# A change to a kernel

A Trainium2 kernel in Tile. Each change is traced through the code before it is run; then its result is given, and at the end why.

## The inputs

From the reference program:

~~~python
kernel_name = 'mk_prb_d1_jaxref_r2_cbaa89'
_drawn_inputs = setup_inputs
def setup_inputs(seed: int=0):
    np.random.seed(seed)
    _w = jnp.asarray
    def _L0_attn_setup():
        import jax, jax.numpy as jnp
        import numpy as np
        import math
        D_MODEL = 512
        NUM_HEADS = 16
        D_HEAD = D_MODEL // NUM_HEADS
        N_FREQ = D_HEAD // 2 + 1
        COMPRESSION_RATIO = 0.5
        def _spectral_filter(t, mask):
            tf = jnp.fft.rfft(t, axis=-1)
            tf = tf * mask
            return jnp.fft.irfft(tf, n=t.shape[-1], axis=-1).astype(t.dtype)
        key = jax.random.key(seed)
        k_x, k_qkv, k_out, k_b, k_m = jax.random.split(key, 5)
        B, S = (2, 1024)
        x = jax.random.normal(k_x, (B, S, D_MODEL), dtype=jnp.float32)
        w_qkv = jax.random.normal(k_qkv, (D_MODEL, 3 * D_MODEL), dtype=jnp.float32) / math.sqrt(D_MODEL)
        w_out = jax.random.normal(k_out, (D_MODEL, D_MODEL), dtype=jnp.float32) / math.sqrt(D_MODEL)
        b_out = jax.random.normal(k_b, (D_MODEL,), dtype=jnp.float32) * 0.01
        init_logit = math.log(COMPRESSION_RATIO / (1.0 - COMPRESSION_RATIO))
        mask_logits = init_logit + 0.1 * jax.random.normal(k_m, (N_FREQ,), dtype=jnp.float32)
        return {'x': x, 'w_qkv': w_qkv, 'w_out': w_out, 'b_out': b_out, 'mask_logits': mask_logits}
    _L0_attn_in = _L0_attn_setup()
    def _L0_ffn_setup():
        import jax, jax.numpy as jnp
        import numpy as np
        EXPERT_NUM = 8
        CAPACITY = 100
        key = jax.random.key(seed)
        k1, k2, k3 = jax.random.split(key, 3)
        B, S, H, E = (8, 1024, 512, EXPERT_NUM)
        x = jax.random.normal(k1, (B, S, H), dtype=jnp.float32)
        w_gate = jax.random.normal(k2, (H, E), dtype=jnp.float32) * 0.02
        w_expert = jax.random.normal(k3, (H, H), dtype=jnp.float32) * 0.02
        b_expert = jnp.zeros((H,), dtype=jnp.float32)
        return {'x': x, 'w_gate': w_gate, 'w_expert': w_expert, 'b_expert': b_expert}
    _L0_ffn_in = _L0_ffn_setup()
    _d = {'L0_attn_x': _L0_attn_in['x'], 'L0_attn_w_qkv': _L0_attn_in['w_qkv'], 'L0_attn_w_out': _L0_attn_in['w_out'], 'L0_attn_b_out': _L0_attn_in['b_out'], 'L0_attn_mask_logits': _L0_attn_in['mask_logits'], 'L0_ffn_w_gate': _L0_ffn_in['w_gate'], 'L0_ffn_w_expert': _L0_ffn_in['w_expert'], 'L0_ffn_b_expert': _L0_ffn_in['b_expert']}
    _x0 = _d['L0_attn_x']
    _d['L0_attn_x'] = jax.random.normal(jax.random.fold_in(jax.random.key(seed), 1), (4, 2048, 512), dtype=_x0.dtype)
    del _x0
    return _d
def setup_inputs(seed=0):
    import zlib
    import numpy as np
    out = dict(_drawn_inputs(seed))
    spreads = {'L0_ffn_b_expert': (0.0, 0.8)}
    factors = {'L0_attn_b_out': 6.026, 'L0_attn_mask_logits': 49.429, 'L0_ffn_w_gate': 6.028}
    for name, (base, spread) in spreads.items():
        noise = np.random.default_rng([zlib.crc32(name.encode()), seed]).standard_normal(out[name].shape)
        drawn = base * np.exp(spread * noise) if base else spread * noise
        out[name] = jnp.asarray(drawn.astype(out[name].dtype))
    for name, factor in factors.items():
        out[name] = (out[name] * factor).astype(out[name].dtype)
    return out
~~~

## The kernel

This version passes the check below.

~~~python
import itertools
import math
from contextlib import ExitStack
from types import SimpleNamespace
import numpy as np
import concourse.bass as bass
import concourse.tile as tile
from concourse import mybir
from concourse._compat import with_exitstack
F32 = mybir.dt.float32
BF16 = mybir.dt.bfloat16
I32 = mybir.dt.int32
AF = mybir.ActivationFunctionType
ALU = mybir.AluOpType
AX = mybir.AxisListType
PSUM = bass.MemoryType.PSUM
DRAM = bass.MemoryType.DRAM
B, S, DM = 4, 2048, 512
H, DH = 16, 32
NF = DH // 2 + 1
E, CAP = 8, 100
P = 128
NT = S // P
NR = DM // P
HG = P // DH
NG = H // HG
QB = 512
NQ = S // QB
TQ = QB // P
SLOTS = E * CAP
ST = -(-SLOTS // P)
NTAB = 4
FAR = 1 << 20
EPS = 1e-5
SCALE = 1.0 / math.sqrt(DH)
WIN = 2
NW = NT // WIN
MAX_AHEAD = 40
def shape_constants():
    d = np.arange(DH)
    angle = 2.0 * np.pi * np.outer(np.arange(NF), d) / DH
    waves = np.concatenate([np.cos(angle), np.sin(angle)])
    waves[[NF, 2 * NF - 1]] = 0.0
    weight = np.full(NF, 2.0 / DH)
    weight[[0, NF - 1]] = 1.0 / DH
    weighted = waves * np.concatenate([weight, weight])[:, None]
    freq = np.stack([np.tile(weighted, (1, P // DH)), np.tile(waves, (1, P // DH))], axis=1)
    i = np.arange(P)
    eye = np.eye(P)
    upto = i[:, None] <= i[None, :]
    same_head = i[:, None] // DH == i[None, :] // DH
    square = np.stack([eye, upto, same_head], axis=1)
    falling = np.broadcast_to(E - np.arange(E), (P, E))
    token = np.arange(NT)[None, :] * P + i[:, None]
    return {
        "c_freq": freq.astype(np.float32),
        "c_square": square.astype(np.float32),
        "c_falling": np.ascontiguousarray(falling, dtype=np.float32),
        "c_token": token.astype(np.float32),
    }
class InOrder:
    def __init__(self, tc, engine):
        self.tc, self.engine = tc, engine
    def __getattr__(self, name):
        act = getattr(self.engine, name)
        def pinned(*args, **kwargs):
            before = len(self.tc.nc.cur_bb.bb.instructions)
            done = act(*args, **kwargs)
            if "dma_start" in name:
                every = self.tc.nc.cur_bb.bb.instructions
                mine = [i for i in every[before:] if i.engine == done.ins.engine and i is not done.ins]
                last = next(i for i in reversed(every[:before]) if i.engine == done.ins.engine)
                for ins in mine:
                    self.tc.add_manual_dep(
                        ins,
                        last.name,
                        mybir.DependencyInfo(mybir.DependencyClass.NoSync, mybir.DependencyReason.DATA),
                        reason="in order",
                    )
                    last = ins
            return self.tc.keep_in_program_order(done)
        return pinned
@with_exitstack
def attention_and_top1_experts(ctx: ExitStack, tc: tile.TileContext, a: dict, out: bass.AP):
    nc = tc.nc
    x = a["L0_attn_x"].rearrange("b (g t p) d -> b g p t d", t=TQ, p=P)
    o = out.rearrange("b (g t p) d -> b g p t d", t=TQ, p=P)
    w_qkv = a["L0_attn_w_qkv"].rearrange("(r p) n -> p r n", p=P)
    const = ctx.enter_context(tc.tile_pool(name="const", bufs=1))
    rows = a["L0_attn_x"].rearrange("b s d -> (b s) d")
    out_rows = out.rearrange("b s d -> (b s) d")
    dram1 = ctx.enter_context(tc.tile_pool(name="dram1", bufs=1, space=DRAM))
    scratch = ctx.enter_context(tc.tile_pool(name="scratch", bufs=2, space=DRAM))
    psum = ctx.enter_context(tc.tile_pool(name="psum", bufs=1, space=PSUM))
    array = psum.tile([P, 8, QB], F32, name="array")
    turns = itertools.cycle(range(8))
    def bank():
        return array[:, next(turns), :]
    def joined(i, j):
        if j == i + 1:
            return [(slice(0, 2), array[:, i : i + 2, :])]
        return [(slice(0, 1), array[:, i : i + 1, :]), (slice(1, 2), array[:, j : j + 1, :])]
    freq = const.tile([2 * NF, 2, P], F32, name="freq")
    nc.scalar.dma_start(out=freq, in_=a["c_freq"])
    square = const.tile([P, 3, P], F32, name="square")
    nc.scalar.dma_start(out=square, in_=a["c_square"])
    ident, upto, same_head = (square[:, j, :] for j in range(3))
    falling = const.tile([P, E], F32, name="falling")
    nc.scalar.dma_start(out=falling, in_=a["c_falling"])
    token = const.tile([P, NT], F32, name="token")
    nc.scalar.dma_start(out=token, in_=a["c_token"])
    mask = const.tile([2 * NF, 1], F32, name="mask")
    logit_col = a["L0_attn_mask_logits"].rearrange("(f o) -> f o", o=1)
    nc.scalar.dma_start(out=mask[0:NF], in_=logit_col)
    nc.scalar.dma_start(out=mask[NF : 2 * NF], in_=logit_col)
    ones = const.tile([P, P], F32, name="ones")
    nc.gpsimd.memset(ones, 1.0)
    ones_b = const.tile([P, P], BF16, name="ones_b")
    nc.gpsimd.memset(ones_b, 1.0)
    eps = const.tile([P, 1], F32, name="eps")
    nc.gpsimd.memset(eps, EPS)
    carry = const.tile([P, E], F32, name="carry")
    nc.gpsimd.memset(carry, 0.0)
    seq = ctx.enter_context(tc.tile_pool(name="seq", bufs=1))
    qkv = ctx.enter_context(tc.tile_pool(name="qkv", bufs=2))
    weights = ctx.enter_context(tc.tile_pool(name="weights", bufs=2))
    chunks = ctx.enter_context(tc.tile_pool(name="chunks", bufs=2))
    probs_pool = ctx.enter_context(tc.tile_pool(name="probs", bufs=2))
    work = ctx.enter_context(tc.tile_pool(name="work", bufs=2))
    small = ctx.enter_context(tc.tile_pool(name="small", bufs=1))
    def chunk(name):
        tag, bufs = ("y", 1) if name == "y" else ("xs", None)
        return chunks.tile([P, TQ, DM], F32, tag=tag, name=name, bufs=bufs)
    def probs(odd):
        name = "odd" if odd else "even"
        return probs_pool.tile([P, 2, 2, QB], F32, tag=name, name=name, bufs=2 if odd else 3)
    wd = [dram1.tile([P, NR, 3, P], F32, name=f"wd{c}") for c in range(NG)]
    raw = {}
    for s in range(2):
        for g in range(NR // 2):
            if g == 0:
                both = probs(s == 1)
            raw[s, g] = both[:, g]
            nc.scalar.dma_start(out=raw[s, g], in_=w_qkv[:, 2 * g : 2 * g + 2, s * DM : (s + 1) * DM])
    for c in range(NG):
        cols = slice(2 * DM + c * P, 2 * DM + (c + 1) * P)
        nc.scalar.dma_start(out=wd[c][:, :, 2, :], in_=w_qkv[:, :, cols])
    nc.scalar.activation(mask, mask, AF.Sigmoid)
    masked = work.tile([P, DM], F32, tag="num", name="masked")[0 : 2 * NF, 0:P]
    nc.vector.tensor_scalar(masked, freq[:, 0, :], mask[:, 0:1], None, ALU.mult)
    pf = bank()[:, 0:P]
    nc.tensor.matmul(pf, lhsT=masked, rhs=freq[:, 1, :], start=True, stop=True)
    filt = work.tile([P, DM], F32, tag="den", name="filt", bufs=1)[:, 0:P]
    nc.vector.tensor_tensor(filt, pf, same_head, ALU.mult)
    on = SimpleNamespace(tensor=nc.tensor, vector=nc.vector, scalar=nc.scalar, gpsimd=nc.gpsimd)
    def filter_weights(c):
        for s in range(2):
            pt, pw = bank(), bank()
            for r in range(NR):
                on.tensor.transpose(
                    pt[:, r * P : (r + 1) * P], raw[s, r // 2][:, r % 2, c * P : (c + 1) * P], ident
                )
            if s == 0:
                both = probs(c == 1)
            wt = both[:, s]
            on.scalar.copy(wt[:, 0, :], pt)
            for r in range(NR):
                at = slice(r * P, (r + 1) * P)
                on.tensor.matmul(pw[:, at], lhsT=wt[:, 0, at], rhs=filt, start=True, stop=True)
            on.scalar.copy(wt[:, 1, :], pw)
            nc.sync.dma_start(out=wd[c][:, :, s, :], in_=wt[:, 1, :].rearrange("p (r n) -> p r n", r=NR))
    xnT = seq.tile([P, NR, S], F32, name="xnT")
    def token_stage(b):
        stats = small.tile([P, NT, 6], F32, name="stats")
        mv = small.tile([P, NT, 2], F32, name="mv")
        rstd = small.tile([P, NT], F32, name="rstd")
        shift = small.tile([P, NT], F32, name="shift")
        held = {}
        def load(n, name="xs"):
            held[n] = chunk(name)
            nc.sync.dma_start(out=held[n], in_=x[b, n])
        def measure(i):
            on.vector.bn_stats(stats[:, i, :], held[i // TQ][:, i % TQ, :])
            on.vector.bn_aggr(mv[:, i, :], stats[:, i, :])
        def bias(i):
            row = held[i // TQ][:, i % TQ, :]
            on.gpsimd.tensor_tensor(row, row, b_out, ALU.add)
        def first_sums(n):
            nc.sync.dma_start(out=o[b, n], in_=held[n])
        def scale(first=0, last=NT):
            at = slice(first, last)
            on.scalar.activation(rstd[:, at], mv[:, at, 1], AF.Sqrt, bias=eps[:, 0:1])
            on.vector.reciprocal(rstd[:, at], rstd[:, at])
            on.gpsimd.tensor_tensor(shift[:, at], mv[:, at, 0], rstd[:, at], ALU.mult)
            on.gpsimd.tensor_scalar(shift[:, at], shift[:, at], -1.0, None, ALU.mult)
        def normalize(i):
            xn = held[i // TQ][:, i % TQ, :]
            on.scalar.activation(xn, xn, AF.Identity, bias=shift[:, i : i + 1], scale=rstd[:, i : i + 1])
        def turn(i):
            for j in (i, i + 1):
                px = bank()
                xn = held[j // TQ][:, j % TQ, :]
                for r in range(NR):
                    on.tensor.transpose(px[:, r * P : (r + 1) * P], xn[:, r * P : (r + 1) * P], ident)
                on.scalar.copy(xnT[:, :, j * P : (j + 1) * P], px.rearrange("p (r n) -> p r n", r=NR))
        logits = small.tile([P, NT, E], F32, name="logits")
        def score(n):
            if n > 0:
                pg = bank()
                for t in range(TQ):
                    on.tensor.transpose(
                        pg[:, t * E : (t + 1) * E], held["byx"][0:E, t * P : (t + 1) * P], ident[0:E, 0:E]
                    )
                on.vector.tensor_copy(
                    logits[:, (n - 1) * TQ : n * TQ, :], pg[:, 0 : TQ * E].rearrange("p (t e) -> p t e", e=E)
                )
            if n < NQ:
                pg = bank()
                for r in range(NR):
                    on.tensor.matmul(
                        pg[0:E, :],
                        lhsT=w_gate[:, r, :],
                        rhs=xnT[:, r, n * QB : (n + 1) * QB],
                        start=(r == 0),
                        stop=(r == NR - 1),
                    )
                held["byx"] = work.tile([P, QB], F32, tag="byx", name="byx", bufs=1)
                on.scalar.copy(held["byx"][0:E, :], pg[0:E, :])
        full = [P, NT, E]
        probs = small.tile(full, F32, name="probs")
        gate = small.tile([P, NT], F32, name="gate")
        first = small.tile([P, NT], F32, name="first")
        top = small.tile([P, NT], F32, name="top")
        total = small.tile([P, NT], F32, name="total")
        slot = small.tile([P, NT], I32, name="slot")
        entry = small.tile([P, NT, 2], F32, name="entry")
        chosen = small.tile(full, F32, name="chosen")
        placed = small.tile(full, F32, name="placed")
        count = small.tile([P, NT], F32, name="count")
        over = small.tile([P, NT], F32, name="over")
        def wide(row):
            return row.unsqueeze(2).to_broadcast(full)
        def below_top():
            on.vector.reduce_max(top, logits, axis=AX.X)
            on.gpsimd.tensor_tensor(probs, logits, wide(top), ALU.subtract)
            on.scalar.activation(probs, probs, AF.Exp)
        def divide():
            on.vector.reduce_sum(total, probs, axis=AX.X)
            on.vector.reciprocal(total, total)
            on.gpsimd.tensor_tensor(probs, probs, wide(total), ALU.mult)
        def best():
            on.vector.reduce_max(gate, probs, axis=AX.X)
            on.vector.tensor_tensor(chosen, probs, wide(gate), ALU.is_equal)
        def ranked():
            on.gpsimd.tensor_tensor(chosen, chosen, falling.unsqueeze(1).to_broadcast(full), ALU.mult)
        def first_best():
            on.vector.reduce_max(first, chosen, axis=AX.X)
            on.vector.tensor_tensor(chosen, chosen, wide(first), ALU.is_equal)
        def place():
            pp = bank()[:, 0 : NT * E]
            on.tensor.matmul(pp, lhsT=upto, rhs=chosen.rearrange("p i e -> p (i e)"), start=True, stop=False)
            before = carry.unsqueeze(1).to_broadcast(full)
            on.tensor.matmul(pp.rearrange("p (i e) -> p i e", e=E), lhsT=ones, rhs=before, start=False, stop=False)
            for i in range(NT - 1):
                later = NT - 1 - i
                on.tensor.matmul(
                    pp[:, (i + 1) * E :].rearrange("p (i e) -> p i e", e=E),
                    lhsT=ones,
                    rhs=chosen[:, i : i + 1, :].to_broadcast([P, later, E]),
                    start=False,
                    stop=(later == 1),
                )
            on.vector.tensor_tensor(placed, pp.rearrange("p (i e) -> p i e", e=E), chosen, ALU.mult)
        def carry_on():
            here = small.tile([P, E], F32, name="here")
            on.vector.reduce_sum(here, chosen.rearrange("p i e -> p e i"), axis=AX.X)
            on.gpsimd.tensor_tensor(carry, carry, here, ALU.add)
        def locate():
            on.vector.reduce_sum(count, placed, axis=AX.X)
            on.gpsimd.tensor_scalar(over, count, float(CAP), float(FAR), ALU.is_gt, ALU.mult)
            on.gpsimd.tensor_tensor(count, count, over, ALU.add)
        def note():
            on.gpsimd.tensor_scalar(over, first, -float(CAP), float(SLOTS - 1), ALU.mult, ALU.add)
            on.gpsimd.tensor_tensor(count, count, over, ALU.add)
            on.gpsimd.tensor_copy(slot, count)
            on.gpsimd.tensor_scalar(entry[:, :, 0], token, float(b * S), None, ALU.add)
            on.gpsimd.tensor_copy(entry[:, :, 1], gate)
        def enter(i):
            on.gpsimd.indirect_dma_start(
                tables[i % NTAB],
                bass.IndirectOffsetOnAxis(ap=slot[:, i : i + 1], axis=0),
                entry[:, i, :],
                None,
                bounds_check=SLOTS - 1,
                oob_is_err=False,
            )
        route = [lambda n=n: score(n) for n in range(NQ + 1)]
        route += [below_top, divide, best, ranked, first_best, place, carry_on, locate, note]
        route += [lambda i=i: enter(i) for i in range(NT)]
        return load, measure, scale, normalize, turn, route, bias, first_sums
    qs, ks, vs = {}, {}, {}
    wg, wo = {}, {}
    def load_qkv_weights(k):
        wg[k] = weights.tile([P, NR, 3, P], F32, name="wg")
        nc.sync.dma_start(out=wg[k], in_=wd[k % NG])
    def load_out_weights(k):
        c = k % NG
        wo[k] = weights.tile([P, DM], F32, name="wo")
        nc.sync.dma_start(out=wo[k], in_=a["L0_attn_w_out"][c * P : (c + 1) * P, :])
    def columns(out, lhsT, rhs, **flags):
        for h in range(HG):
            at = slice(DH * h, DH * (h + 1))
            on.tensor.matmul(out[at], lhsT=lhsT[:, at], rhs=rhs, **flags)
    def query_key(k, n, s):
        cols = slice(n * QB, (n + 1) * QB)
        pq = bank()
        for r in range(NR):
            columns(pq, wg[k][:, r, s, :], xnT[:, r, cols], start=(r == 0), stop=(r == NR - 1))
        if s == 0:
            qs[k, n] = qkv.tile([P, QB], F32, tag="q", name="q", bufs=5)
            on.scalar.copy(qs[k, n], pq)
        else:
            if n == 0:
                ks[k] = qkv.tile([P, S], F32, tag="k", name="k")
            on.scalar.copy(ks[k][:, cols], pq)
    def value(k, n):
        if n == 0:
            vs[k] = qkv.tile([P, NT, P], F32, tag="v", name="v")
        pv = bank()
        for t in range(TQ):
            i = n * TQ + t
            tok = slice(t * P, (t + 1) * P)
            for r in range(NR):
                columns(
                    pv[:, tok],
                    xnT[:, r, i * P : (i + 1) * P],
                    wg[k][:, r, 2, :],
                    start=(r == 0),
                    stop=(r == NR - 1),
                )
        on.scalar.copy(vs[k][:, n * TQ : (n + 1) * TQ, :], pv.rearrange("p (t d) -> p t d", t=TQ))
    def projections(k):
        order = [(query_key, 0, 1), (query_key, 0, 0)]
        order += [(query_key, n, 1) for n in range(1, NQ)] + [(query_key, 1, 0)]
        order += [(value, n) for n in range(NQ)] + [(query_key, n, 0) for n in range(2, NQ)]
        return [lambda f=f, at=at: f(k, *at) for f, *at in order]
    stream = [
        (k, n, m, t, u)
        for k in range(B * NG)
        for n in range(NQ)
        for m in range(NQ)
        for t in range(TQ)
        for u in (1, 0)
    ]
    parts, negms = {}, {}
    full_blocks = []
    def max_matmuls(item, half):
        k, n, m, t, u = item
        for h in range(2):
            at = DH * (2 * u + h)
            on.tensor.matmul(
                array[:, half[h], :],
                lhsT=qs[k, n][at : at + DH, t * P : (t + 1) * P],
                rhs=ks[k][at : at + DH, m * QB : (m + 1) * QB],
                start=True,
                stop=True,
            )
    def max_reduce(item, half):
        k, n, m, t, u = item
        if (k, n) not in parts:
            parts[k, n] = small.tile([P, HG, TQ, NQ], F32, name="part", bufs=2)
        for heads, scored in joined(*half):
            part = parts[k, n][:, 2 * u : 2 * u + 2, t, m]
            on.vector.reduce_max(part[:, heads], scored, axis=AX.X)
        if (m, t, u) == (NQ - 1, TQ - 1, 0):
            full_blocks.append((k, n))
    negs = {}
    def max_negate(k, n):
        negs[k, n] = small.tile([P, HG * TQ], F32, name="neg")
        part = parts.pop((k, n)).rearrange("p h t m -> p (h t) m")
        on.vector.tensor_reduce(negs[k, n], part, AX.X, ALU.max, negate=True)
    def max_close(k, n):
        pn = bank()[0 : HG * TQ, 0:P]
        on.tensor.matmul(pn, lhsT=negs.pop((k, n)), rhs=ident, start=True, stop=True)
        rest = small.tile([HG * TQ, P], F32, name="rest")
        row = small.tile([HG * TQ, 3, P], BF16, name="row", bufs=2)
        on.scalar.copy(rest, pn)
        on.gpsimd.tensor_copy(row[:, 0, :], rest)
        for i in (1, 2):
            on.gpsimd.tensor_tensor(rest, rest, row[:, i - 1, :], ALU.subtract)
            on.gpsimd.tensor_copy(row[:, i, :], rest)
        negms[k, n] = qkv.tile([P, QB], BF16, tag="negm", name="negm", bufs=3)
        for i in range(3):
            nc.sync.dma_start(out=negms[k, n][i::DH, :], in_=row[:, i, :])
    taken = {}
    def expert_steps():
        def begin():
            w_exp = chunk("w_exp")
            nc.sync.dma_start(out=w_exp, in_=a["L0_ffn_w_expert"].rearrange("(r p) n -> p r n", p=P))
            b_exp = work.tile([P, DM], F32, tag="b_exp", name="b_exp", bufs=1)
            nc.sync.dma_start(out=b_exp, in_=a["L0_ffn_b_expert"].partition_broadcast(P))
            entries = small.tile([P, NTAB, ST, 2], F32, name="entries")
            for i, table in enumerate(tables):
                nc.sync.dma_start(out=entries[:, i], in_=table.rearrange("(t p) c -> p t c", p=P))
            entry = small.tile([P, ST, 2], F32, name="entry1")
            for i, op in enumerate((ALU.min, ALU.max)):
                on.vector.tensor_reduce(
                    entry[:, :, i], entries[:, :, :, i].rearrange("p n t -> p t n"), AX.X, op
                )
            who = small.tile([P, ST], I32, name="who")
            on.vector.tensor_copy(who, entry[:, :, 0])
            xg = [chunk("xg"), small.tile([P, ST - TQ, DM], F32, name="xg1")]
            for half in xg:
                on.gpsimd.memset(half, 0.0)
            mv = small.tile([P, ST, 2], F32, name="mv1")
            index = [bass.IndirectOffsetOnAxis(ap=who[:, i : i + 1], axis=0) for i in range(ST)]
            bound = {"bounds_check": B * S - 1, "oob_is_err": False}
            taken.update(mv=mv, w_exp=w_exp, b_exp=b_exp, entry=entry, index=index, bound=bound, xg=xg)
        def row(i):
            return taken["xg"][i // TQ][:, i % TQ, :]
        def fetch(i):
            on.gpsimd.indirect_dma_start(row(i), None, rows, taken["index"][i], **taken["bound"])
        def measure(i):
            stats = small.tile([P, 6], F32, name="stats1")
            on.vector.bn_stats(stats, row(i))
            on.vector.bn_aggr(taken["mv"][:, i, :], stats)
        def scale():
            rstd = small.tile([P, ST], F32, name="rstd1")
            on.scalar.activation(rstd, taken["mv"][:, :, 1], AF.Sqrt, bias=eps[:, 0:1])
            on.vector.reciprocal(rstd, rstd)
            shift = small.tile([P, ST], F32, name="shift1")
            on.gpsimd.tensor_tensor(shift, taken["mv"][:, :, 0], rstd, ALU.mult)
            on.gpsimd.tensor_scalar(shift, shift, -1.0, None, ALU.mult)
            taken.update(rstd=rstd, shift=shift)
        def expert(i):
            if i >= 2:
                at = slice(i - 2, i - 1)
                pe = bank()
                for r in range(NR):
                    on.tensor.matmul(
                        pe,
                        lhsT=taken["xt"][:, r * P : (r + 1) * P],
                        rhs=taken["w_exp"][:, r, :],
                        start=(r == 0),
                        stop=(r == NR - 1),
                    )
                on.vector.tensor_tensor(row(i - 2), pe, taken["b_exp"], ALU.add)
            if 1 <= i <= ST:
                px = bank()
                for r in range(NR):
                    on.tensor.transpose(px[:, r * P : (r + 1) * P], row(i - 1)[:, r * P : (r + 1) * P], ident)
                taken["xt"] = work.tile([P, QB], F32, tag="byx", name="xt", bufs=1)
                on.scalar.copy(taken["xt"], px)
            if i >= 2:
                on.scalar.activation(row(i - 2), row(i - 2), AF.Copy, scale=taken["entry"][:, at, 1])
            if i < ST:
                at = slice(i, i + 1)
                on.scalar.activation(
                    row(i), row(i), AF.Identity, bias=taken["shift"][:, at], scale=taken["rstd"][:, at]
                )
        return begin, fetch, measure, scale, expert
    def gather_row(i):
        taken["sum"] = work.tile([P, DM], F32, tag="byx", name="yg", bufs=1)
        on.gpsimd.indirect_dma_start(taken["sum"], None, out_rows, taken["index"][i], **taken["bound"])
    def add_row(i):
        row = taken["xg"][i // TQ][:, i % TQ, :]
        on.gpsimd.tensor_tensor(row, row, taken["sum"], ALU.add)
    def scatter_row(i):
        row = taken["xg"][i // TQ][:, i % TQ, :]
        on.gpsimd.indirect_dma_start(out_rows, taken["index"][i], row, None, **taken["bound"])
    def scores(k, n, j, u, half):
        for h in range(2):
            at = DH * (2 * u + h)
            on.tensor.matmul(
                half[h],
                lhsT=ks[k][at : at + DH, j * P : (j + 1) * P],
                rhs=qs[k, n][at : at + DH, :],
                start=False,
                stop=True,
            )
    def shift(k, n, u, half):
        for h in range(2):
            at = DH * (2 * u + h)
            on.tensor.matmul(
                half[h],
                lhsT=ones_b[at : at + 3, :],
                rhs=negms[k, n][at : at + 3, :],
                start=True,
                stop=False,
            )
    def four_heads(out, weights, pr, **flags):
        for h in range(HG):
            at = slice(DH * h, DH * (h + 1))
            on.tensor.matmul(out[at], lhsT=weights(at), rhs=pr[:, h // 2, h % 2, :], **flags)
    def products(k, n, j, tile, num):
        po = bank()
        four_heads(po, lambda at: vs[k][:, j, at], tile, start=True, stop=True)
        if j == 0:
            on.scalar.copy(num, po)
        else:
            on.vector.tensor_tensor(num, num, po, ALU.add)
    def row_sums(tiles):
        pf = bank()
        for tile in tiles:
            four_heads(pf, lambda at: ones[:, 0:DH], tile, start=tile is tiles[0], stop=tile is tiles[-1])
        return pf
    def project(k, ot, t):
        pj = bank()
        columns(pj, ot[:, t * P : (t + 1) * P], wo[k], start=True, stop=True)
        return pj
    def close_steps(k, n, num, acc):
        b = k // NG
        held = {}
        def fold():
            den = work.tile([P, QB], F32, tag="den", name="den", bufs=1)
            on.scalar.copy(den, row_sums([acc]))
            held["sums"] = scratch.tile([HG, QB], F32, name="sums")
            nc.sync.dma_start(out=held["sums"], in_=den[0::DH, :])
        def fetch():
            held["few"] = small.tile([P, HG * QB // P], F32, name="few", bufs=2)
            nc.sync.dma_start(out=held["few"], in_=held["sums"].rearrange("h (c e) -> (h c) e", e=HG * QB // P))
        def invert():
            on.vector.reciprocal(held["few"], held["few"])
            held["inverse"] = scratch.tile([HG, QB], F32, name="inverse")
            nc.sync.dma_start(
                out=held["inverse"].rearrange("h (c e) -> (h c) e", e=HG * QB // P), in_=held["few"]
            )
        def spread():
            held["factor"] = work.tile([P, QB], F32, tag="factor", name="factor", bufs=1)
            for h in range(HG):
                nc.sync.dma_start(
                    out=held["factor"][DH * h : DH * (h + 1)], in_=held["inverse"][h].partition_broadcast(DH)
                )
        def divide():
            held["ot"] = work.tile([P, QB], F32, tag="ot", name="ot")
            on.gpsimd.tensor_tensor(held["ot"], num, held["factor"], ALU.mult)
        def result(t):
            if t == 0:
                held["y"] = chunk("y")
            on.scalar.copy(held["y"][:, t, :], project(k, held["ot"], t))
        def add():
            on.gpsimd.dma_start(out=o[b, n], in_=held["y"], accum_op=ALU.add)
        steps = [(2, fold), (3, fetch), (4, invert), (5, spread), (6, divide)]
        return steps + [(7, result, 0), (7, result, 1), (8, result, 2), (8, result, 3), (9, add)]
    def close_last(k, n, num, tiles, y):
        b = k // NG
        pf = row_sums(tiles)
        ot = work.tile([P, QB], F32, tag="ot", name="ot")
        den = work.tile([P, QB], F32, tag="den", name="den", bufs=1)
        for t in range(TQ):
            cols = slice(t * P, (t + 1) * P)
            on.vector.reciprocal(den[:, cols], pf[:, cols])
            on.gpsimd.tensor_tensor(ot[:, cols], num[:, cols], den[:, cols], ALU.mult)
        for t in range(TQ):
            on.vector.tensor_tensor(y[:, t, :], y[:, t, :], project(k, ot, t), ALU.add)
            if t % 2 == 1:
                nc.sync.dma_start(out=o[b, n, :, t - 1 : t + 1, :], in_=y[:, t - 1 : t + 1, :])
    load, measure, scale, normalize, turn, first_route, first_bias, first_sums = token_stage(0)
    for n in range(NQ):
        tiles = range(n * TQ, (n + 1) * TQ)
        load(n, "y" if n == 2 else "xs")
        for i in tiles:
            measure(i)
        scale(tiles[0], tiles[-1] + 1)
        for i in tiles:
            normalize(i)
            if i % 2 == 1:
                turn(i - 1)
        if n == 0:
            filter_weights(0)
            load_qkv_weights(0)
    w_gate = const.tile([P, NR, E], F32, name="w_gate")
    nc.scalar.dma_start(out=w_gate, in_=a["L0_ffn_w_gate"].rearrange("(r p) e -> p r e", p=P))
    b_out = const.tile([P, DM], F32, name="b_out")
    nc.scalar.dma_start(out=b_out, in_=a["L0_attn_b_out"].partition_broadcast(P))
    tables = [dram1.tile([ST * P, 2], F32, name=f"table{i}") for i in range(NTAB)]
    nobody = const.tile([P, ST, 2], F32, name="nobody")
    nc.gpsimd.memset(nobody, 0.0)
    nc.gpsimd.memset(nobody[:, :, 0], float(FAR))
    for table in tables:
        nc.sync.dma_start(out=table.rearrange("(t p) c -> p t c", p=P), in_=nobody)
    load_out_weights(0)
    first_projections = projections(0)
    for step in first_projections[:2]:
        step()
    ahead, first_projections = first_projections[2:7], first_projections[7:]
    on.tensor, on.vector, on.scalar, on.gpsimd = (
        InOrder(tc, engine) for engine in (nc.tensor, nc.vector, nc.scalar, nc.gpsimd)
    )
    closing = {}
    for i, item in enumerate(stream[:MAX_AHEAD]):
        if i % 4 == 0 and ahead:
            ahead.pop(0)()
        if i % 10 == 9 and i < 30:
            filter_weights(i // 10 + 1)
        if i == 30:
            early = small.tile([P, 1], F32, name="early")
            on.scalar.activation(early, eps, AF.Exp)
        half = next(turns), next(turns)
        max_matmuls(item, half)
        max_reduce(item, half)
        while full_blocks:
            closing[i + 2] = full_blocks.pop(0)
            max_negate(*closing[i + 2])
        if i in closing:
            max_close(*closing[i])
    load_qkv_weights(1)
    GW = NQ * NW
    agenda = [[] for _ in range(B * NG * GW + 2 * NW)]
    def at(window, step, *args):
        agenda[window].append(lambda: step(*args))
    stage = {}
    def begin_stage(b):
        stage["all"] = token_stage(b)
    def in_stage(which, *args):
        stage["all"][which](*args)
    def follow_route(i):
        stage["all"][5][i]()
    def place_experts(start):
        begin, fetch, measure, scale, expert = expert_steps()
        first = start + 18
        at(first, begin)
        for i in range(ST):
            at(first + 1 + i, fetch, i)
            at(first + 3 + i, measure, i)
        at(first + 11, scale)
        for i in range(ST + 2):
            at(first + 12 + i, expert, i)
        for i in range(ST):
            free = start + GW + i * NW + 10
            for step in (gather_row, add_row, scatter_row):
                at(free, step, i)
                free += 1
    def plan(k):
        b, c = divmod(k, NG)
        start = k * GW
        if k == 0:
            for i, step in enumerate(first_projections):
                at(i, step)
            for i, step in enumerate(first_route):
                at(NW + i, step)
            for n in range(NQ):
                at(1 + 4 * n, load, n)
                for i in range(TQ):
                    at(3 + 4 * n + i // 2, first_bias, n * TQ + i)
                at(5 + 4 * n, first_sums, n)
        if k == (B - 1) * NG:
            place_experts(start)
        if k + 1 == B * NG:
            return
        at(start + GW // 2, load_out_weights, k + 1)
        if k + 2 < B * NG:
            at(start + GW // 2, load_qkv_weights, k + 2)
        first, last = len(first_projections) if k == 0 else 0, GW - 1
        if c == NG - 2 and b + 1 < B:
            at(start + 10, begin_stage, b + 1)
            for n in range(NQ):
                at(start + 11 + 4 * n, in_stage, 0, n)
                at(start + 18 + 4 * n, in_stage, 7, n)
            for i in range(NT):
                at(start + 13 + i, in_stage, 1, i)
                at(start + 14 + i, in_stage, 6, i)
            at(start + GW - 2, in_stage, 2)
            at(start + GW - 2, in_stage, 0, 0)
            at(start + GW - 1, in_stage, 0, 1)
        elif c == NG - 1:
            for n in (2, 3):
                at(start + 2 * n - 1, in_stage, 0, n)
            for i in range(NT):
                at(start + i // 2 + i // 8, in_stage, 3, i)
                if i % 2 == 1:
                    at(start + i // 2 + i // 8 + 1, in_stage, 4, i - 1)
            for i in range(len(first_route)):
                at(start + 10 + i, follow_route, i)
            first, last = 10, GW
        steps = projections(k + 1)
        for i, step in enumerate(steps):
            at(start + first + (last - first) * i // len(steps), step)
    def pair(first, second):
        on.gpsimd.dma_start(out=first, in_=second, accum_op=ALU.add)
    def add_to(acc, tile):
        for u in range(2):
            on.gpsimd.tensor_tensor(acc[:, u], acc[:, u], tile[:, u], ALU.add)
    pairs, adds = {}, {}
    left = None
    window = 0
    maxima = stream[MAX_AHEAD:]
    for k in range(B * NG):
        plan(k)
        for n in range(NQ):
            num = work.tile([P, QB], F32, tag="num", name="num")
            acc = probs_pool.tile([P, 2, 2, QB], F32, tag="acc", name="acc")
            tiles = {0: acc}
            for w in range(NW):
                even, odd = w * WIN, w * WIN + 1
                if window in pairs:
                    pair(*pairs.pop(window))
                if window in adds:
                    add_to(*adds.pop(window))
                here = agenda[window]
                cut = (len(here) + 1) // 2
                for j in (even, odd):
                    if j > 0:
                        tiles[j] = probs(j == odd)
                    for u in range(2):
                        half = bank(), bank()
                        mate = maxima.pop(0) if maxima else None
                        shift(k, n, u, half)
                        if mate:
                            mh = next(turns), next(turns)
                            max_matmuls(mate, mh)
                        scores(k, n, j, u, half)
                        for h in range(2):
                            on.scalar.activation(tiles[j][:, u, h, :], half[h], AF.Exp, scale=SCALE)
                        if mate:
                            max_reduce(mate, mh)
                    while full_blocks:
                        block = full_blocks.pop(0)
                        max_negate(*block)
                        at(window + 1, max_close, *block)
                    if left:
                        products(*left)
                    left = k, n, j, tiles[j], num
                    for step in here[:cut] if j == even else here[cut:]:
                        step()
                last = (k, n) == (B * NG - 1, NQ - 1)
                if not last or w < NW - 1:
                    pairs[window + 1] = tiles[even], tiles[odd]
                    if 0 < w and not (last and w == NW - 2):
                        adds[window + 2] = acc, tiles[even]
                if last and w == NW - 2:
                    y = chunk("xs")
                    nc.sync.dma_start(out=y, in_=o[B - 1, n])
                window += 1
            if not last:
                for after, *step in close_steps(k, n, num, acc):
                    at(window + after, *step)
    products(*left)
    for step in agenda[window]:
        step()
    close_last(k, n, num, [acc, *(tiles[j] for j in (NT - 4, NT - 2, NT - 1))], y)
    for steps in agenda[window + 1 :]:
        for step in steps:
            step()
_INS = [
    "L0_attn_x",
    "L0_attn_w_qkv",
    "L0_attn_w_out",
    "L0_attn_b_out",
    "L0_attn_mask_logits",
    "L0_ffn_w_gate",
    "L0_ffn_w_expert",
    "L0_ffn_b_expert",
]
def kernel(**inputs):
    import concourse.bacc as bacc
    from concourse.bass_utils import run_bass_kernel_spmd
    nc = bacc.Bacc("TRN2", target_bir_lowering=False, num_devices=1)
    host = {n: np.ascontiguousarray(inputs[n]) for n in _INS}
    host.update(shape_constants())
    arrays, args = {}, {}
    for name, value in host.items():
        arrays[f"in_{name}_dram"] = value
        args[name] = nc.dram_tensor(
            f"in_{name}_dram", value.shape, mybir.dt.from_np(value.dtype), kind="ExternalInput"
        ).ap()
    out = nc.dram_tensor("out_0_dram", (B, S, DM), F32, kind="ExternalOutput").ap()
    with tile.TileContext(nc) as tc:
        attention_and_top1_experts(tc, args, out)
    r = run_bass_kernel_spmd(nc, [arrays], core_ids=[0])
    return r.results[0]["out_0_dram"]
~~~

## The check

Each version is built for the chip and then run in the instruction-level simulator with its race detector on. The run must end, and the outputs must be finite and agree with the reference within bounds. A version can fail by a data race, a semaphore race, a deadlock, NaN or inf, wrong values, a read of memory that it has not written, or a refusal by the build. The simulator fills memory that was never written with NaN and refuses most reads of bytes that still belong to an earlier tile. Tile gives a tile its slot at its first write; tiles of one tag take their slots in the order in which the code first writes them, while other ready work may be reordered; a deadlock over slots is found when the kernel is built.

## Change 1, to the kernel above

~~~diff
--- before.py
+++ after.py
@@ -125,7 +125,7 @@
     qkv = ctx.enter_context(tc.tile_pool(name="qkv", bufs=2))
     weights = ctx.enter_context(tc.tile_pool(name="weights", bufs=2))
     chunks = ctx.enter_context(tc.tile_pool(name="chunks", bufs=2))
-    probs_pool = ctx.enter_context(tc.tile_pool(name="probs", bufs=2))
+    probs_pool = ctx.enter_context(tc.tile_pool(name="probs", bufs=3))
     work = ctx.enter_context(tc.tile_pool(name="work", bufs=2))
     small = ctx.enter_context(tc.tile_pool(name="small", bufs=1))
     def chunk(name):
@@ -133,7 +133,7 @@
         return chunks.tile([P, TQ, DM], F32, tag=tag, name=name, bufs=bufs)
     def probs(odd):
         name = "odd" if odd else "even"
-        return probs_pool.tile([P, 2, 2, QB], F32, tag=name, name=name, bufs=2 if odd else 3)
+        return probs_pool.tile([P, 2, 2, QB], F32, tag=name, name=name, bufs=3 if odd else 5)
     wd = [dram1.tile([P, NR, 3, P], F32, name=f"wd{c}") for c in range(NG)]
     raw = {}
     for s in range(2):
@@ -240,6 +240,10 @@
         over = small.tile([P, NT], F32, name="over")
         def wide(row):
             return row.unsqueeze(2).to_broadcast(full)
+        def in_array(of):
+            copy = bank()[:, 0 : NT * E].rearrange("p (i e) -> p i e", e=E)
+            on.scalar.copy(copy, of)
+            return copy
         def below_top():
             on.vector.reduce_max(top, logits, axis=AX.X)
             on.gpsimd.tensor_tensor(probs, logits, wide(top), ALU.subtract)
@@ -250,12 +254,12 @@
             on.gpsimd.tensor_tensor(probs, probs, wide(total), ALU.mult)
         def best():
             on.vector.reduce_max(gate, probs, axis=AX.X)
-            on.vector.tensor_tensor(chosen, probs, wide(gate), ALU.is_equal)
+            on.vector.tensor_tensor(chosen, in_array(probs), wide(gate), ALU.is_equal)
         def ranked():
             on.gpsimd.tensor_tensor(chosen, chosen, falling.unsqueeze(1).to_broadcast(full), ALU.mult)
         def first_best():
             on.vector.reduce_max(first, chosen, axis=AX.X)
-            on.vector.tensor_tensor(chosen, chosen, wide(first), ALU.is_equal)
+            on.vector.tensor_tensor(chosen, in_array(chosen), wide(first), ALU.is_equal)
         def place():
             pp = bank()[:, 0 : NT * E]
             on.tensor.matmul(pp, lhsT=upto, rhs=chosen.rearrange("p i e -> p (i e)"), start=True, stop=False)
@@ -301,7 +305,7 @@
     qs, ks, vs = {}, {}, {}
     wg, wo = {}, {}
     def load_qkv_weights(k):
-        wg[k] = weights.tile([P, NR, 3, P], F32, name="wg")
+        wg[k] = weights.tile([P, NR, 3, P], F32, name="wg", bufs=1)
         nc.sync.dma_start(out=wg[k], in_=wd[k % NG])
     def load_out_weights(k):
         c = k % NG
@@ -532,7 +536,7 @@
                     out=held["factor"][DH * h : DH * (h + 1)], in_=held["inverse"][h].partition_broadcast(DH)
                 )
         def divide():
-            held["ot"] = work.tile([P, QB], F32, tag="ot", name="ot")
+            held["ot"] = work.tile([P, QB], F32, tag="ot", name="ot", bufs=1)
             on.gpsimd.tensor_tensor(held["ot"], num, held["factor"], ALU.mult)
         def result(t):
             if t == 0:
@@ -540,12 +544,12 @@
             on.scalar.copy(held["y"][:, t, :], project(k, held["ot"], t))
         def add():
             on.gpsimd.dma_start(out=o[b, n], in_=held["y"], accum_op=ALU.add)
-        steps = [(2, fold), (3, fetch), (4, invert), (5, spread), (6, divide)]
-        return steps + [(7, result, 0), (7, result, 1), (8, result, 2), (8, result, 3), (9, add)]
+        steps = [(2, fold), (3, fetch), (4, invert), (5, spread), (7, divide)]
+        return steps + [(8, result, 0), (8, result, 1), (9, result, 2), (9, result, 3), (10, add)]
     def close_last(k, n, num, tiles, y):
         b = k // NG
         pf = row_sums(tiles)
-        ot = work.tile([P, QB], F32, tag="ot", name="ot")
+        ot = work.tile([P, QB], F32, tag="factor", name="ot", bufs=1)
         den = work.tile([P, QB], F32, tag="den", name="den", bufs=1)
         for t in range(TQ):
             cols = slice(t * P, (t + 1) * P)
@@ -604,7 +608,6 @@
             max_negate(*closing[i + 2])
         if i in closing:
             max_close(*closing[i])
-    load_qkv_weights(1)
     GW = NQ * NW
     agenda = [[] for _ in range(B * NG * GW + 2 * NW)]
     def at(window, step, *args):
@@ -627,7 +630,7 @@
         for i in range(ST + 2):
             at(first + 12 + i, expert, i)
         for i in range(ST):
-            free = start + GW + i * NW + 10
+            free = start + GW + i * NW + 11
             for step in (gather_row, add_row, scatter_row):
                 at(free, step, i)
                 free += 1
@@ -650,8 +653,10 @@
             return
         at(start + GW // 2, load_out_weights, k + 1)
         if k + 2 < B * NG:
-            at(start + GW // 2, load_qkv_weights, k + 2)
-        first, last = len(first_projections) if k == 0 else 0, GW - 1
+            at(start + GW - 1, load_qkv_weights, k + 2)
+        if k == 0:
+            at(len(first_projections), load_qkv_weights, 1)
+        first, last = len(first_projections) + 2 if k == 0 else 0, GW - 1
         if c == NG - 2 and b + 1 < B:
             at(start + 10, begin_stage, b + 1)
             for n in range(NQ):
@@ -672,15 +677,15 @@
                     at(start + i // 2 + i // 8 + 1, in_stage, 4, i - 1)
             for i in range(len(first_route)):
                 at(start + 10 + i, follow_route, i)
-            first, last = 10, GW
+            first, last = 10, GW - 1
         steps = projections(k + 1)
         for i, step in enumerate(steps):
             at(start + first + (last - first) * i // len(steps), step)
     def pair(first, second):
         on.gpsimd.dma_start(out=first, in_=second, accum_op=ALU.add)
-    def add_to(acc, tile):
+    def add_to(tile, sum_before):
         for u in range(2):
-            on.gpsimd.tensor_tensor(acc[:, u], acc[:, u], tile[:, u], ALU.add)
+            on.gpsimd.tensor_tensor(tile[:, u], tile[:, u], sum_before[:, u], ALU.add)
     pairs, adds = {}, {}
     left = None
     window = 0
@@ -689,8 +694,7 @@
         plan(k)
         for n in range(NQ):
             num = work.tile([P, QB], F32, tag="num", name="num")
-            acc = probs_pool.tile([P, 2, 2, QB], F32, tag="acc", name="acc")
-            tiles = {0: acc}
+            tiles = {}
             for w in range(NW):
                 even, odd = w * WIN, w * WIN + 1
                 if window in pairs:
@@ -700,8 +704,7 @@
                 here = agenda[window]
                 cut = (len(here) + 1) // 2
                 for j in (even, odd):
-                    if j > 0:
-                        tiles[j] = probs(j == odd)
+                    tiles[j] = probs(j == odd)
                     for u in range(2):
                         half = bank(), bank()
                         mate = maxima.pop(0) if maxima else None
@@ -727,18 +730,18 @@
                 if not last or w < NW - 1:
                     pairs[window + 1] = tiles[even], tiles[odd]
                     if 0 < w and not (last and w == NW - 2):
-                        adds[window + 2] = acc, tiles[even]
+                        adds[window + 2] = tiles[even], tiles[even - WIN]
                 if last and w == NW - 2:
                     y = chunk("xs")
                     nc.sync.dma_start(out=y, in_=o[B - 1, n])
                 window += 1
             if not last:
-                for after, *step in close_steps(k, n, num, acc):
+                for after, *step in close_steps(k, n, num, tiles[NT - WIN]):
                     at(window + after, *step)
     products(*left)
     for step in agenda[window]:
         step()
-    close_last(k, n, num, [acc, *(tiles[j] for j in (NT - 4, NT - 2, NT - 1))], y)
+    close_last(k, n, num, [tiles[j] for j in (NT - 6, NT - 4, NT - 2, NT - 1)], y)
     for steps in agenda[window + 1 :]:
         for step in steps:
             step()
~~~

### Trace

1. Hunks in order.
 - `probs_pool` default `bufs` 2→3; tag `even` 3→5, tag `odd` 2→3; each tile is 4·512·4 = 8192 B per partition.
 - New `in_array`: a ScalarE copy into `bank()[:, 0:128]`, used by `best` and `first_best`.
 - `wg` gets `bufs=1` (6144 B per slot).
 - `ot` in `divide` gets `bufs=1` (2048 B); `divide`, `result`, `add` move one window later.
 - `ot` of `close_last` takes tag `factor`.
 - `load_qkv_weights(1)` moves to window 5 of k=0; the load for k+2 moves from `GW // 2` to `GW - 1`.
 - Scatter windows move from +10 to +11.
 - Projection ranges: k=0 starts two windows later; the `NG - 1` case ends at `GW - 1`.
 - `acc` disappears: `add_to` now adds the earlier even tile's sum into the later one; `fold` and `close_last` take even tiles.

2. Space. Before: even 24576, odd 16384, acc 16384, total 57344 B. After: 40960 + 24576 = 65536 B, plus 8192. `wg` gives back 6144 and `ot` 2048, together 8192. The net is exactly 0 bytes. `factor` already had one 2048-byte slot, and the new user has the same shape.

3. Setup use of the tags. Even is taken by `raw` s=0, then filter c=0, 2, 3: four of five slots. Odd is taken by `raw` s=1 and c=1: two of three. The last `raw` reader is `filter_weights(3)` at i=29, before any main-loop tile is written.

4. Running sum, first trips. Window w=0 writes `tiles[0]`, `tiles[1]`; w=1 begins with the pair 0 += 1. Does `products` still need the unpaired even tile? `products(*left)` for the even tile is written while j is odd in the same window, and the odd tile is only read by the pair. For w=1, `adds[window + 2] = tiles[even], tiles[even - WIN]` gives 2 += 0 at w=3; the pair 2 += 3 was written at w=2, and 0 += 1 at w=1. All orders are as the sum needs, and Tile tracks these accesses.

5. Middle and end of an ordinary block. w=4 gives 8 += 6 at w=6, after 6 += 4 at w=5. For w=7, with W0 the next block's first window, the pair 14 += 15 is at W0, 12 += 10 is also at W0, and 14 += 12 at W0+1. `fold` at W0+2 reads `tiles[NT - WIN]`, tile 14, holding all sixteen. `tiles = {}` is new per block, but the queued tuples keep the handles.

6. Could five even slots lock up? The tile of window v is last read by the add at v+3, or by `fold` at v+3 for a block's last tile. Its slot is next written at v+5. Every release precedes the reuse in code order. An odd tile is done in v+1, and its slot returns at v+3.

7. The last block. w=6 queues pair 12 += 13 but no add; w=5 queues 10 += 8 for w=7; w=7 queues nothing. So 10 covers 0 to 11, 12 covers 12 and 13, and 14, 15 are single. `(NT - 6, NT - 4, NT - 2, NT - 1)` is 10, 12, 14, 15: nothing is missed or doubled.

8. Single `wg`. `first_projections` is 12 − 2 − 5 = 5 steps in windows 0 to 4; all read `wg[0]`. The load of 1 is at window 5, and `filter_weights(1)` wrote `wd[1]` at i=9. Projections(1) run at 7 + 24i/12: 7 to 29. The load of 2 is at 31. For other k they run at 31i//12, 0 to 28; for `NG - 1` at 10 + 21i//12, 10 to 29. The load of k+2 at 31 then follows the last reader of `wg[k+1]`, and projections(k+2) start at 32 or later. The last load, 15, is planned by k=13. No tile waits on a later reader.

9. Are projected tiles still in time for the maxima? Forty items ahead at four per window is ten windows: k+1 is first wanted at window 22. In the latest case its first six key and query steps fall at 10, 11, 13, 15, 17, 18, and the maxima want the next key chunks at 24, 26, 28. Queries: at window 29 live are (k,3) and four of k+1, five for `bufs=5`. This closes.

10. Shifted close. `divide` at W0+7 reads `num`; the slot's next first write is the `products` of W0+8. One window remains, in the right order. `factor` is rewritten at W0+13. `ot` is read to W0+9 and rewritten at W0+15; `y` is free at W0+10 and written again at W0+16.

11. The tail. For n=2 of the last k, W0=504: `divide` falls at 511, results at 512 and 513, `add` at 514, under the agenda's 528 entries. `close_last` comes between results 1 and 2. With its `ot` on tag `ot`, one slot would have a reader still to come; it uses `factor` instead, whose last reader is the `divide` at 511. `den` was released by the fold at 506.

12. Output accumulation. Adds now fall at windows 2 mod 8, gathers at 3, `add_row` at 4, scatters at 5, so no add falls between a gather and its scatter. The last scatter is 416 + 48 + 13 = 477, before `y` reads `o[B - 1, n]` at 510. `first_sums` for n=0 of batch 0 is at 5, its first add at 18.

13. `in_array`. ScalarE writes fp32, so the 4-byte PSUM write rule of the Trainium skill holds; 128 columns fit a bank. VectorE then has one PSUM input and one SBUF broadcast; the skill allows at most one from PSUM. `probs` there is the local tile. Can `first_best` destroy `chosen` early? The copy reads it before the VectorE write, and that write reads the copy.

14. The extra bank shifts the cycle. Does a pair 7, 0 break? `joined` returns two single-bank views in that case. Open `shift`/`scores` groups hold two banks, with only two taken between, so `in_array` enters no open group. ScalarE writes leave the accumulate bits alone, and the next group on the bank begins with `start=True`. Bank reuse between engines is ordered by Tile's bank tracking. The equality test needs an unaltered fp32 copy; ScalarE computes fp32 internally and a plain copy should keep the value.

15. Weighing. No fault was found. The riskiest new access is the single `wg` slot rewritten at `start + GW - 1`, closed by `first, last = 10, GW - 1`, which keeps the last reader at 29. Next is the tail `ot`, closed by its `factor` tag. The forecast is a pass; the remaining doubt is an unseen builder limit or the exactness of the copy.

Verdict before the run: it passes the check (chance of passing: 88 in 100).

### Result

The version passed the check. It also gave the right result on a Trainium2 chip.

## Why change 1 passed

A near version deadlocked:

~~~text
DeadlockException: Deadlock detected!
Tile ot_38214 (needed by I-38217, InstTensorTensor from kernel.py::68) is waiting for a slot of tag 'ot' (without tag= or offset=, a tile's tag is its name) of pool 'work' (bufs=1); all of that tag's slots are held by ot_38162.
If the tiles on a line above must be live at the same time, raise bufs= for their tag or give some of them another tag.
  line 771, in kernel: with tile.TileContext(nc) as tc:
~~~

From that version to this one:

~~~diff
--- before.py
+++ after.py
@@ -550,5 +550,5 @@
         b = k // NG
         pf = row_sums(tiles)
-        ot = work.tile([P, QB], F32, tag="ot", name="ot", bufs=1)
+        ot = work.tile([P, QB], F32, tag="factor", name="ot", bufs=1)
         den = work.tile([P, QB], F32, tag="den", name="den", bufs=1)
         for t in range(TQ):
~~~

The likeliest place to break is the tail, because `divide` now asks for `ot` with `bufs=1` and the close runs one window later. For `n=2` of the last `k`, `close_steps` is planned at window 504: `(7, divide)` at 511, results 0 and 1 at 512, results 2 and 3 at 513. After the loop the code runs `agenda[512]`, then `close_last`, then `agenda[window + 1 :]`. So `close_last` first writes its own `ot` while results 2 and 3 still have to read the earlier one.

The line `ot = work.tile([P, QB], F32, tag="factor", name="ot", bufs=1)` keeps it right: the last `factor` reader is the `divide` at 511, written before `close_last`.

The near version had `tag="ot"` there. Its message says that an `InstTensorTensor` needs tile `ot_38214`, which waits for tag `ot` with `bufs=1`, held by `ot_38162`. That instruction is likely the `on.gpsimd.tensor_tensor(ot[:, cols], ...)` of `close_last`. The holder is likely the `n=2` block's `ot`, whose remaining readers the code writes later. The deciding rule has two parts, beside the code order that `InOrder` keeps on each engine here, so that results 2 and 3 cannot run ahead of `close_last`. That tiles of one tag are first written in code order is stated under "The check"; that a slot stays taken until its tile's last reader agrees with the message's "are held by".

The trace in hindsight. The forecast was right. Step 11 decided it: it placed `close_last` between results 1 and 2, named the single `ot` slot as the trap and `factor` as the escape; the near version's message bears this out. Step 15 ranks this only second. Its "closed by `first, last = 10, GW - 1`" is false: with the old `GW` the last projection would fall at 10 + 242//12 = 30, still before the load at 31. What puts that load behind the last reader of `wg[k+1]` is `at(start + GW - 1, load_qkv_weights, k + 2)`. In step 4, "the odd tile is only read by the pair" is true only as saying that the pair does not write it: `products` reads the odd tile too, in the next window, as step 6 allows. The recounts of the other steps hold, the zero net space and the 10, 12, 14, 15 tile list included. The result settles the doubts over a builder limit and the ScalarE copy for these inputs, in the simulator and, by the separate chip run, on trn2.

To carry over. When a tag is cut to one slot and its readers are moved later, check the epilogue for code that first writes that tag between two readers of the earlier tile, and whether it takes another tag whose last reader is already written.
